# A change to a kernel

A Trainium2 kernel in Tile for eight cores. Each change is traced through the code before it is run; then its result is given, and at the end why.

## The reference

~~~python
import numpy as np
import jax
import jax.numpy as jnp
def _softmax(x, axis=-1):
    return jax.nn.softmax(x, axis=axis)
def _gelu(x):
    return jax.nn.gelu(x, approximate=True)
def _silu(x):
    return jax.nn.silu(x)
def _sigmoid(x):
    return jax.nn.sigmoid(x)
def _layernorm(x, axis=-1, eps=1e-05):
    m = jnp.mean(x, axis=axis, keepdims=True)
    v = jnp.var(x, axis=axis, keepdims=True)
    return (x - m) / jnp.sqrt(v + eps)
def _scatter_add(tgt, idx, src, axis=0):
    return tgt.at[idx].add(src)
def _segment_sum(src, seg, n):
    return jax.ops.segment_sum(src, seg, n)
kernel_name = 'mk_macaron_d1_jaxref_r4_a2a419'
def setup_float32(seed: int=0):
    np.random.seed(seed)
    _w = jnp.asarray
    def _L0_attn_setup():
        import jax, jax.numpy as jnp
        import numpy as np
        D_MODEL = 256
        N_HEADS = 16
        HEAD_DIM = D_MODEL // N_HEADS
        ROPE_THETA = 10000.0
        def _rope_cache(seq_len, head_dim, dtype, theta=ROPE_THETA):
            half = head_dim // 2
            inv_freq = 1.0 / theta ** (jnp.arange(half, dtype=jnp.float32) / half)
            t = jnp.arange(seq_len, dtype=jnp.float32)
            freqs = jnp.outer(t, inv_freq)
            emb = jnp.concatenate([freqs, freqs], axis=-1)
            return (jnp.cos(emb).astype(dtype), jnp.sin(emb).astype(dtype))
        def _rotate_half(x):
            d = x.shape[-1]
            x1, x2 = (x[..., :d // 2], x[..., d // 2:])
            return jnp.concatenate([-x2, x1], axis=-1)
        def _apply_rope(x, cos, sin):
            return x * cos + _rotate_half(x) * sin
        key = jax.random.key(0)
        ks = jax.random.split(key, 9)
        B, L, D = (2, 512, D_MODEL)
        s = 1.0 / np.sqrt(D)
        return {'x': jax.random.normal(ks[0], (B, L, D), dtype=jnp.float32), 'Wq': jax.random.normal(ks[1], (D, D), dtype=jnp.float32) * s, 'bq': jnp.zeros((D,), dtype=jnp.float32), 'Wk': jax.random.normal(ks[2], (D, D), dtype=jnp.float32) * s, 'bk': jnp.zeros((D,), dtype=jnp.float32), 'Wv': jax.random.normal(ks[3], (D, D), dtype=jnp.float32) * s, 'bv': jnp.zeros((D,), dtype=jnp.float32), 'Wo': jax.random.normal(ks[4], (D, D), dtype=jnp.float32) * s, 'bo': jnp.zeros((D,), dtype=jnp.float32)}
    _L0_attn_in = _L0_attn_setup()
    def _L0_ffn_setup():
        import jax, jax.numpy as jnp
        import numpy as np
        NUM_EXPERTS = 8
        TOP_K = 2
        key = jax.random.key(0)
        ks = jax.random.split(key, 4)
        B, S, H, F = (4, 1024, 256, 1024)
        x = jax.random.normal(ks[0], (B, S, H), dtype=jnp.float32)
        router_w = jax.random.normal(ks[1], (H, NUM_EXPERTS), dtype=jnp.float32) * 0.02
        w1 = jax.random.normal(ks[2], (H, F), dtype=jnp.float32) * 0.02
        b1 = jnp.zeros((F,), dtype=jnp.float32)
        w2 = jax.random.normal(ks[3], (F, H), dtype=jnp.float32) * 0.02
        b2 = jnp.zeros((H,), dtype=jnp.float32)
        return {'x': x, 'router_w': router_w, 'w1': w1, 'b1': b1, 'w2': w2, 'b2': b2}
    _L0_ffn_in = _L0_ffn_setup()
    _d = {'L0_attn_x': _L0_attn_in['x'], 'L0_attn_Wq': _L0_attn_in['Wq'], 'L0_attn_bq': _L0_attn_in['bq'], 'L0_attn_Wk': _L0_attn_in['Wk'], 'L0_attn_bk': _L0_attn_in['bk'], 'L0_attn_Wv': _L0_attn_in['Wv'], 'L0_attn_bv': _L0_attn_in['bv'], 'L0_attn_Wo': _L0_attn_in['Wo'], 'L0_attn_bo': _L0_attn_in['bo'], 'L0_ffn_router_w': _L0_ffn_in['router_w'], 'L0_ffn_w1': _L0_ffn_in['w1'], 'L0_ffn_b1': _L0_ffn_in['b1'], 'L0_ffn_w2': _L0_ffn_in['w2'], 'L0_ffn_b2': _L0_ffn_in['b2']}
    _x0 = _d['L0_attn_x']
    _d['L0_attn_x'] = jax.random.normal(jax.random.fold_in(jax.random.key(0), 1), (4, 2048, 256), dtype=_x0.dtype)
    del _x0
    return _d
def reference_float32(L0_attn_x, L0_attn_Wq, L0_attn_bq, L0_attn_Wk, L0_attn_bk, L0_attn_Wv, L0_attn_bv, L0_attn_Wo, L0_attn_bo, L0_ffn_router_w, L0_ffn_w1, L0_ffn_b1, L0_ffn_w2, L0_ffn_b2):
    def _L0_attn_ref(x, Wq, bq, Wk, bk, Wv, bv, Wo, bo):
        import jax, jax.numpy as jnp
        import numpy as np
        D_MODEL = 256
        N_HEADS = 16
        HEAD_DIM = D_MODEL // N_HEADS
        ROPE_THETA = 10000.0
        def _rope_cache(seq_len, head_dim, dtype, theta=ROPE_THETA):
            half = head_dim // 2
            inv_freq = 1.0 / theta ** (jnp.arange(half, dtype=jnp.float32) / half)
            t = jnp.arange(seq_len, dtype=jnp.float32)
            freqs = jnp.outer(t, inv_freq)
            emb = jnp.concatenate([freqs, freqs], axis=-1)
            return (jnp.cos(emb).astype(dtype), jnp.sin(emb).astype(dtype))
        def _rotate_half(x):
            d = x.shape[-1]
            x1, x2 = (x[..., :d // 2], x[..., d // 2:])
            return jnp.concatenate([-x2, x1], axis=-1)
        def _apply_rope(x, cos, sin):
            return x * cos + _rotate_half(x) * sin
        B, L, D = x.shape
        H, Hd = (N_HEADS, HEAD_DIM)
        scale = Hd ** (-0.5)
        def proj(W, b):
            return (x @ W.T + b).reshape(B, L, H, Hd).transpose(0, 2, 1, 3)
        q = proj(Wq, bq)
        k = proj(Wk, bk)
        v = proj(Wv, bv)
        cos, sin = _rope_cache(L, Hd, x.dtype)
        q = _apply_rope(q, cos, sin)
        k = _apply_rope(k, cos, sin)
        scores = jnp.einsum('bhqd,bhkd->bhqk', q, k) * scale
        attn = jax.nn.softmax(scores, axis=-1)
        ctx = jnp.einsum('bhqk,bhkd->bhqd', attn, v)
        ctx = ctx.transpose(0, 2, 1, 3).reshape(B, L, D)
        return ctx @ Wo.T + bo
    def _L0_ffn_ref(x, router_w, w1, b1, w2, b2):
        import jax, jax.numpy as jnp
        import numpy as np
        NUM_EXPERTS = 8
        TOP_K = 2
        B, S, H = x.shape
        xt = x.reshape(-1, H)
        router_logits = jnp.matmul(xt, router_w)
        router_probs = jax.nn.softmax(router_logits, axis=-1)
        top_k_probs, top_k_indices = jax.lax.top_k(router_probs, TOP_K)
        top_k_probs = top_k_probs / jnp.sum(top_k_probs, axis=-1, keepdims=True)
        one_hot = jax.nn.one_hot(top_k_indices, NUM_EXPERTS, dtype=xt.dtype)
        combine = jnp.einsum('tk,tke->te', top_k_probs, one_hot)
        expert_out = jnp.matmul(jax.nn.gelu(jnp.matmul(xt, w1) + b1), w2) + b2
        out = expert_out * jnp.sum(combine, axis=-1, keepdims=True)
        return out.reshape(B, S, H)
    x = L0_attn_x
    x = x + 0.5 * _L0_ffn_ref(_layernorm(x, axis=-1), L0_ffn_router_w, L0_ffn_w1, L0_ffn_b1, L0_ffn_w2, L0_ffn_b2)
    x = x + _L0_attn_ref(_layernorm(x, axis=-1), L0_attn_Wq, L0_attn_bq, L0_attn_Wk, L0_attn_bk, L0_attn_Wv, L0_attn_bv, L0_attn_Wo, L0_attn_bo)
    x = x + 0.5 * _L0_ffn_ref(_layernorm(x, axis=-1), L0_ffn_router_w, L0_ffn_w1, L0_ffn_b1, L0_ffn_w2, L0_ffn_b2)
    return x
_drawn_inputs = setup_float32
def setup_float32(seed=0):
    import zlib
    import numpy as np
    out = dict(_drawn_inputs(seed))
    spreads = {'L0_attn_bq': (0.0, 0.8),
     'L0_attn_bk': (0.0, 0.8),
     'L0_attn_bv': (0.0, 0.1),
     'L0_attn_bo': (0.0, 0.1),
     'L0_ffn_b1': (0.0, 0.1),
     'L0_ffn_b2': (0.0, 0.1)}
    factors = {'L0_ffn_router_w': 8.0}
    for name, (base, spread) in spreads.items():
        noise = np.random.default_rng([zlib.crc32(name.encode()), seed]).standard_normal(out[name].shape)
        drawn = base * np.exp(spread * noise) if base else spread * noise
        out[name] = jnp.asarray(drawn.astype(out[name].dtype))
    for name, factor in factors.items():
        out[name] = (out[name] * factor).astype(out[name].dtype)
    return out
def setup_inputs():
    return {k: jnp.asarray(v).astype(jnp.bfloat16) for k, v in setup_float32(0).items()}
def reference(**inputs):
    out = reference_float32(**{k: v.astype(jnp.float32) for k, v in inputs.items()})
    return jax.tree.map(lambda v: v.astype(jnp.bfloat16), out)
~~~

## The kernel

This version passes the check below. Parts that the changes do not touch are left out, as marked.

~~~python
import numpy as np
import ml_dtypes
import concourse.bass as bass
import concourse.tile as tile
from concourse import mybir
from concourse.libnrt import PhysicalAddress, logical_to_physical_core_id
from concourse.kernels.custom_comms.operand import get_peer_info
ACT = mybir.ActivationFunctionType
ALU = mybir.AluOpType
AX = mybir.AxisListType
F32 = mybir.dt.float32
BF = mybir.dt.bfloat16
ET = mybir.EngineType
P = 128
D = 256
NH = 16
NT = 8
CT = 4
CW = CT * P
NF = 8
SCALE = 0.25
EPS = 1e-5
GC0 = 0.7978845608028654
GC1 = 0.044715
HOLD = 1.001
def input_shard_spec():
    return {"L0_attn_x": (("core_a", "core_b"), "hbm", None)}
def _constants():
# ... lines 29 to 38 left out
    ident = np.eye(P, dtype=np.float32).astype(ml_dtypes.bfloat16)
# ... lines 40 to 57 left out
def kernel(tc, ins, outs):
# ... lines 59 to 63 left out
    x_in = ins["L0_attn_x"][0].rearrange("(p n) d -> p n d", n=NT)
    out_view = outs[0].rearrange("b (h p n) d -> (b h) p n d", h=2, n=NT)
    import contextlib
    with contextlib.ExitStack() as es:
        cp = es.enter_context(tc.sbuf_pool(name="const", bufs=1))
        wp = es.enter_context(tc.sbuf_pool(name="work", bufs=2))
        ptp = es.enter_context(tc.sbuf_pool(name="pt", bufs=6))
        ps_s = es.enter_context(tc.psum_pool(name="ps_s", bufs=3))
        ps_a = es.enter_context(tc.psum_pool(name="ps_a", bufs=1))
        ps_m = es.enter_context(tc.psum_pool(name="ps_m", bufs=1))
        def ctile(shape, dt, name):
            return cp.tile(shape, dt, name=name, tag=name)
        def pmisc(shape, dt, name):
            return ps_m.tile(shape, dt, name=name, tag="misc")
        def pacc(shape, dt, name):
            return ps_a.tile(shape, dt, name=name, tag="acc")
        def pbig(shape, dt, name):
            return ps_s.tile(shape, dt, name=name, tag="s")
        xp = [ctile([P, CT, D], BF, f"x{c}") for c in range(2)]
        wraw = {k: ctile([P, 2, D], BF, f"raw{k}") for k in ("Wk", "Wq", "Wv", "Wo")}
        mats = ctile([P, 2 * P + 68], BF, "mats")
        ident, fold, sel = mats[:, 0:P], mats[:, P : 2 * P], mats[:, 2 * P :]
# ... lines 86 to 91 stand in the diff
        def wview(k):
            return ins[k].rearrange("(c p) f -> p c f", p=P)
        nc.sync.dma_start(out=xp[0][:, 0:2, :], in_=x_in[:, 0:2, :])
        nc.scalar.dma_start(out=xp[0][:, 2:4, :], in_=x_in[:, 2:4, :])
        nc.sync.dma_start(out=mats[:], in_=d_mats[:, :])
        nc.scalar.dma_start(out=wraw["Wk"][:], in_=wview("L0_attn_Wk"))
        nc.sync.dma_start(out=wraw["Wq"][:], in_=wview("L0_attn_Wq"))
        nc.scalar.dma_start(out=w1[:], in_=wview("L0_ffn_w1"))
        nc.sync.dma_start(out=b1r[:], in_=ins["L0_ffn_b1"][:].rearrange("(t p) -> t p", p=P))
        nc.sync.dma_start(out=rw[:], in_=wview("L0_ffn_router_w"))
        nc.sync.dma_start(out=xp[1][:], in_=x_in[:, CT:, :])
        nc.sync.dma_start(out=w2[:], in_=wview("L0_ffn_w2"))
        nc.sync.dma_start(out=wraw["Wv"][:], in_=wview("L0_attn_Wv"))
        nc.sync.dma_start(out=wraw["Wo"][:], in_=wview("L0_attn_Wo"))
        nc.sync.dma_start(out=rope[:], in_=d_table[bass.ds(pid * P, P), :])
        for i, k in enumerate(["L0_ffn_b2", "L0_attn_bq", "L0_attn_bk", "L0_attn_bv", "L0_attn_bo"]):
            nc.gpsimd.dma_start(out=rows[0:1, i, :], in_=ins[k][:].unsqueeze(0))
        warm = ctile([P, CW], BF, "warm")
        nc.vector.memset(warm[:], 0.0)
        ones = ctile([1, CW], BF, "ones")
        nc.vector.memset(ones[:], 1.0)
        nhalf = ctile([P, CT], F32, "nhalf")
        nc.gpsimd.memset(nhalf[:], -0.5)
        va = [ctile([P, CT, NH, 32], BF, f"va{c}") for c in range(4)]
        kT = [ctile([P, 4, CW], BF, f"kT{c}") for c in range(4)]
        qT = [ctile([P, 4, CW], BF, f"qT{c}") for c in range(2)]
        b1 = ctile([P, NF], F32, "b1")
        wT = {}
        bqk = {k: ctile([P, 4], F32, f"P{k}") for k in ("bq", "bk")}
        bvb = ctile([P, D], F32, "bvb")
        x1 = [ctile([P, CT, D], F32, f"x1_{c}") for c in range(2)]
# ... lines 123 to 162 stand in the diff
                    nc.tensor.matmul(lp[:, t, :], lhsT=xnT[:, c, t * P : (t + 1) * P], rhs=rw[:, c, :],
                                     start=(c == 0), stop=(c == 1))
            m = wp.tile([P, CT, 1], F32, name=f"rm{tag}", tag="rm")
            l = wp.tile([P, CT, 8], F32, name=f"rl{tag}", tag="rl")
            nc.vector.tensor_reduce(m[:, :n], lp[:, :n], axis=AX.X, op=ALU.max)
            nc.vector.tensor_tensor(l[:, :n], lp[:, :n], m[:, :n].to_broadcast([P, n, 8]), op=ALU.subtract)
            return l
        def router_exp(l, n, tag):
            e = wp.tile([P, CT, 8], F32, name=f"re{tag}", tag="re")
            nc.scalar.activation(e[:, :n], l[:, :n], ACT.Exp)
            return e
        def router_w(e, n, tag):
            z = wp.tile([P, CT, 1], F32, name=f"rz{tag}", tag="rz")
            top = wp.tile([P, CT, 8], F32, name=f"rt{tag}", tag="rt")
            w = wp.tile([P, CT, 1], F32, name=f"rw{tag}", tag="rwt", bufs=4)
            nc.vector.tensor_reduce(z[:, :n], e[:, :n], axis=AX.X, op=ALU.add)
            nc.vector.reciprocal(z[:, :n], z[:, :n])
            nc.vector.tensor_tensor(e[:, :n], e[:, :n], z[:, :n].to_broadcast([P, n, 8]), op=ALU.mult)
            for t in range(n):
                nc.vector.max(top[:, t, :], e[:, t, :])
            nc.vector.tensor_tensor(z[:, :n], top[:, :n, 0:1], top[:, :n, 1:2], op=ALU.add)
            nc.vector.reciprocal(z[:, :n], z[:, :n])
            nc.vector.tensor_tensor(top[:, :n, 0:2], top[:, :n, 0:2], z[:, :n].to_broadcast([P, n, 2]), op=ALU.mult)
            nc.vector.scalar_tensor_tensor(w[:, :n], top[:, :n, 0:1], 0.0, top[:, :n, 1:2], op0=ALU.add, op1=ALU.add)
# ... lines 187 to 255 stand in the diff
            for i in range(2):
                for o in range(2):
                    nc.tensor.transpose(ps[:, i, o * P : (o + 1) * P], wraw[k][:, o, i * P : (i + 1) * P], ident)
            if k in ("Wk", "Wq"):
                t = ctile([P, 2, NH, 32], BF, f"T{k}")
                v = ps[:].rearrange("p c (h d) -> p c h d", d=16)
                nc.scalar.copy(t[:, :, :, 0:16], v)
                nc.scalar.activation(t[:, :, :, 16:24], v[:, :, :, 8:16], ACT.Copy, scale=-1.0)
                nc.scalar.copy(t[:, :, :, 24:32], v[:, :, :, 0:8])
            else:
                t = ctile([P, 2, D], BF, f"T{k}")
                nc.vector.tensor_copy(t[:], ps[:])
            wT[k] = t
        def prep_bias_rows():
            for i, k in ((1, "bq"), (2, "bk")):
                t = ctile([1, NH, 32], BF, f"T{k}")
                v = rows[0:1, i, :].rearrange("p (h d) -> p h d", d=16)
                nc.gpsimd.tensor_copy(t[:, :, 0:16], v)
                nc.gpsimd.tensor_scalar(t[:, :, 16:24], v[:, :, 8:16], -1.0, None, op0=ALU.mult)
                nc.gpsimd.tensor_copy(t[:, :, 24:32], v[:, :, 0:8])
                wT[k] = t
        def prep_bias():
            ps = pacc([P, 8 + D], F32, "bps")
            for i, k in ((0, "bq"), (1, "bk")):
                for g in range(4):
                    nc.tensor.matmul(ps[:, 4 * i + g : 4 * i + g + 1], lhsT=wT[k][0:1, 4 * g : 4 * g + 4, :],
                                     rhs=ones[0:1, 0:1], start=True, stop=True)
            nc.tensor.matmul(ps[:, 8:], lhsT=ones[0:1, :P], rhs=rows[0:1, 3, :], start=True, stop=True)
            def evacuate():
                nc.vector.tensor_copy(bqk["bq"][:], ps[:, 0:4])
# ... lines 286 to 321 stand in the diff
                                         start=(i == 0), stop=(i == 1))
# ... lines 323 to 329 stand in the diff
                (recv,) = cc.sems
                for arm in tc.SwitchCoreId([ET.Pool], n=128):
                    peer_pid, rid, mask = _route(arm, (arm.logical % 8) ^ 1)
                    cc.remote_dma(kT[2 + c][:], kT[c][:], remote_sem=recv, pid=peer_pid, routing_id=rid, dma_engine_mask=mask)
                    cc.remote_dma(va[2 + c][:], va[c][:], remote_sem=recv, pid=peer_pid, routing_id=rid, dma_engine_mask=mask)
# ... lines 335 to 340 stand in the diff
                for arm in tc.SwitchCoreId([ET.Pool, ET.SP], n=128):
                    rank = arm.logical % 8
                    if rank == 0:
                        total = 0
                        for r in range(1, 8):
                            src = PhysicalAddress.from_phys(
                                logical_to_physical_core_id(arm.logical + r, arm.pa.node_id), node_id=arm.pa.node_id)
# ... lines 348 to 356 stand in the diff
                                      dma_engine_mask=mask)
        def mk_batches():
            out = []
            def seg(name, q0, n, kts, partial):
                m = 512 // n
                for g in range(4):
                    for i in range(0, len(kts), m):
                        out.append(dict(seg=name, q0=q0, n=n, g=g, kts=kts[i : i + m], first=i == 0,
                                        last=i + m >= len(kts), partial=partial))
# ... lines 366 to 371 left out
            for k, b in enumerate(out):
# ... lines 373 to 393 left out
        def emit_pv(b):
            n, g = b["n"], b["g"]
            if b["first"]:
                acc_now[0] = ps_a.tile([P, CW], F32, name=f"acc{b['id']}", tag="acc")
            acc = acc_now[0]
            for m, kt in enumerate(b["kts"]):
                kc, kk = divmod(kt, CT)
                for j in range(4):
                    nc.tensor.matmul(acc[32 * j : 32 * j + 32, :n], lhsT=va[kc][:, kk, 4 * g + j, :],
                                     rhs=b["p"][j // 2][:, j % 2, m * n : (m + 1) * n],
                                     start=(b["first"] and m == 0), stop=(b["last"] and m == len(b["kts"]) - 1),
                                     tile_position=(0, 32 * j))
            if not b["last"]:
                return None
            with tc.high_priority():
# ... lines 409 to 411 left out
                if b["partial"] == 1:
                    nc.vector.tensor_tensor(part[g][:], acc[:], part[g][:], op=ALU.add)
                    return None
                fin = wp.tile([P, CW], BF, name=f"fin{b['id']}", tag="fin", bufs=4)
                if b["partial"] == 2:
                    nc.vector.tensor_tensor(fin[:], acc[:], part[g][:], op=ALU.add)
                else:
# ... lines 419 to 424 stand in the diff
            ctx = ctx_of[t0]
            yield 99
            ps = pmisc([P, n, 68], F32, f"nz{name}{g}")
            for t in range(n):
                nc.tensor.matmul(ps[:, t, :], lhsT=fin[:, t * P : (t + 1) * P], rhs=sel, start=True, stop=True)
            rec = recs[:, g, t0 : t0 + n, :]
            nc.vector.reciprocal(rec, ps[:, :, 64:68])
            nc.vector.tensor_tensor(
# ... lines 433 to 476 stand in the diff
                yield from ffn2_mm(ps[:], hT, t)
                nc.vector.scalar_tensor_tensor(y[:, t, :], ps[:], w[:, t, :], x2[:, t0 + t, :],
                                               op0=ALU.mult, op1=ALU.add)
                yield 99
# ... lines 481 to 501 stand in the diff
            exchange(1)
            for g in range(4):
# ... lines 504 to 564 stand in the diff
                yield from k_group(0, 1, an, pmisc)
                yield from q_group(0, 1, an, pmisc)
                yield from k_group(0, 2, an, pmisc)
                yield from k_group(0, 3, an, pmisc)
                exchange(0)
                yield from q_group(0, 2, an, pmisc)
# ... lines 571 to 586 stand in the diff
                        queue.pop(0)
            def pump_norm():
                if norms and safe[0] and next(norms[0], None) is None:
# ... lines 590 to 592 left out
            for k, b in enumerate(batches):
                if k > 0:
# ... lines 595 to 612 stand in the diff
                if not safe[0]:
                    pump(1)
            while queue:
                pump(1000)
~~~

## The check

Each version is built for the chip and then run in the instruction-level simulator with its race detector on. The run must end, and the outputs must be finite and agree with the reference within bounds. A version can fail by a data race, a semaphore race, a deadlock, NaN or inf, wrong values, a read of memory that it has not written, or a refusal by the build. The simulator fills memory that was never written with NaN and refuses most reads of bytes that still belong to an earlier tile. Tile gives a tile its slot at its first write; tiles of one tag take their slots in the order in which the code first writes them, while other ready work may be reordered; a deadlock over slots is found when the kernel is built.

## Change 1, to the kernel above

~~~diff
--- before.py
+++ after.py
@@ -86,6 +86,7 @@
         w1 = ctile([P, 2, 1024], BF, "w1")
         w2 = ctile([P, NF, D], BF, "w2")
         b1r = ctile([NF, P], BF, "b1r")
+        blk = ctile([NF, NF, P], BF, "blk")
         rw = ctile([P, 2, 8], BF, "rw")
         rope = ctile([P, 1024], F32, "rope")
         rows = ctile([1, 5, D], BF, "rows")
@@ -123,40 +124,54 @@
         x2 = ctile([P, NT, D], F32, "x2")
         part = [ctile([P, CW], F32, f"part{g}") for g in range(4)]
         recs = ctile([P, 4, NT, 4], F32, "recs")
-        def ln_stats(src, n, tag, before=None):
+        def ln_pair_stats(src, a, b, mv, st, tag):
+            r = wp.tile([P, 2], F32, name=f"rs{tag}{a}", tag="rs", bufs=6)
+            for t in range(a, b):
+                nc.vector.bn_stats(st[:, t, :], src[:, t, :])
+            for t in range(a, b):
+                nc.vector.bn_aggr(mv[:, t, :], st[:, t, :])
+            nc.gpsimd.tensor_scalar(r[:, : b - a], mv[:, a:b, 1], EPS, None, op0=ALU.add)
+            nc.gpsimd.tensor_tensor(r[:, : b - a], r[:, : b - a], nhalf[:, : b - a], op=ALU.pow)
+            return r
+        def ln_pair_norm(src, dst, a, b, mv, r, eng):
+            for t in range(a, b):
+                eng.tensor_scalar(dst[:, t, :], src[:, t, :], mv[:, t, 0:1], r[:, t - a : t - a + 1],
+                                  op0=ALU.subtract, op1=ALU.mult)
+        def ln_gen(src, dst, n, tag, before=None, pool_first=False):
             st = wp.tile([P, CT, 6], F32, name=f"st{tag}", tag="st")
             mv = wp.tile([P, CT, 2], F32, name=f"mv{tag}", tag="mv")
-            rs = {}
+            rs = []
             for a in range(0, n, 2):
                 b = min(a + 2, n)
-                r = wp.tile([P, 2], F32, name=f"rs{tag}{a}", tag="rs", bufs=6)
-                for t in range(a, b):
-                    if before is not None:
+                if before is not None:
+                    for t in range(a, b):
                         before(t)
-                for t in range(a, b):
-                    nc.vector.bn_stats(st[:, t, :], src[:, t, :])
-                for t in range(a, b):
-                    nc.vector.bn_aggr(mv[:, t, :], st[:, t, :])
-                nc.gpsimd.tensor_scalar(r[:, : b - a], mv[:, a:b, 1], EPS, None, op0=ALU.add)
-                nc.gpsimd.tensor_tensor(r[:, : b - a], r[:, : b - a], nhalf[:, : b - a], op=ALU.pow)
-                for t in range(a, b):
-                    rs[t] = r[:, t - a : t - a + 1]
-            return mv, rs
-        def ln_norm(src, dst, n, stats):
-            mv, rs = stats
-            for t in range(n):
-                nc.vector.tensor_scalar(dst[:, t, :], src[:, t, :], mv[:, t, 0:1], rs[t], op0=ALU.subtract, op1=ALU.mult)
-        def layernorm(src, dst, n, tag):
-            ln_norm(src, dst, n, ln_stats(src, n, tag))
-        def transposed(src, n, tag, pool=None, copy=None):
+                rs.append(ln_pair_stats(src, a, b, mv, st, tag))
+                if a == 0 and pool_first:
+                    ln_pair_norm(src, dst, a, b, mv, rs[0], nc.gpsimd)
+                yield 99
+            for i, a in enumerate(range(0, n, 2)):
+                if not (a == 0 and pool_first):
+                    ln_pair_norm(src, dst, a, min(a + 2, n), mv, rs[i], nc.vector)
+                    yield 99
+        def layernorm(*args, **kw):
+            run(ln_gen(*args, **kw))
+        def transpose_gen(src, n, tag, out, pool=None, copy=None):
             w = n * P
             dst = wp.tile([P, 2, w], BF, name=f"tT{tag}", tag=f"tT{n}")
             ps = (pool or pmisc)([P, 2, w], BF, f"tp{tag}")
             for t in range(n):
+                if t == 2:
+                    yield HOLD
                 for c in range(2):
                     nc.tensor.transpose(ps[:, c, t * P : (t + 1) * P], src[:, t, c * P : (c + 1) * P], ident)
             (copy or nc.vector.tensor_copy)(dst[:], ps[:])
-            return dst
+            out.append(dst)
+            yield 99
+        def transposed(*args, **kw):
+            out = []
+            run(transpose_gen(*args, out, **kw))
+            return out[0]
         def router_mm(xnT, n, tag, lp):
             for t in range(n):
                 for c in range(2):
@@ -187,69 +202,77 @@
             nc.vector.tensor_scalar(w[:, :n], w[:, :n], 0.5, None, op0=ALU.mult)
             return w
         def ffn2_mm(ps, hT, t):
+            nc.tensor.matmul(ps, lhsT=ones[:, :P], rhs=rows[0:1, 0, :], start=True, stop=False)
             for f in range(NF):
-                nc.tensor.matmul(ps, lhsT=hT[:, f, t * P : (t + 1) * P], rhs=w2[:, f, :], start=(f == 0), stop=False)
-                if f % 2 == 1:
+                nc.tensor.matmul(ps, lhsT=hT[:, f, t * P : (t + 1) * P], rhs=w2[:, f, :], start=False, stop=(f == NF - 1))
+                if f % 2 == 1 and f < NF - 1:
                     yield HOLD
-            nc.tensor.matmul(ps, lhsT=ones[:, :P], rhs=rows[0:1, 0, :], start=False, stop=True)
         def run(gen):
             for _ in gen:
                 pass
-        def hidden_direct(xnT, n, tag):
+        def hidden_direct(xnT, tag, after):
+            hT = wp.tile([P, NF, CW], BF, name=f"hT{tag}", tag="hT4", bufs=2)
+            for f0 in range(0, NF, 2):
+                ps = pbig([P, 2, CW], F32, f"hp{tag}{f0}")
+                for a in range(2):
+                    for c in range(2):
+                        nc.tensor.matmul(ps[:, a, :], lhsT=w1[:, c, (f0 + a) * P : (f0 + a + 1) * P], rhs=xnT[:, c, :],
+                                         start=(c == 0), stop=(c == 1))
+                for a in range(2):
+                    nc.scalar.activation(hT[:, f0 + a, :], ps[:, a, :], ACT.Gelu_apprx_tanh, bias=b1[:, f0 + a : f0 + a + 1])
+                after(f0, hT)
+            return hT
+        def hidden_last(make_xnT, tag):
+            hT = wp.tile([P, NF, P], BF, name=f"hT{tag}", tag="hT1", bufs=1)
+            ps = pbig([P, 2, 4, P], F32, f"hp{tag}")
+            for a in range(2):
+                nc.tensor.matmul(ps[:, a], lhsT=b1r[:], rhs=blk[:, 4 * a : 4 * a + 4, :], start=True, stop=False)
+            xnT = make_xnT()
+            for f in range(NF):
+                for c in range(2):
+                    nc.tensor.matmul(ps[:, f // 4, f % 4, :], lhsT=w1[:, c, f * P : (f + 1) * P], rhs=xnT[:, c, :],
+                                     start=False, stop=(c == 1 and f % 4 == 3))
+            def gelu():
+                for a in range(2):
+                    nc.scalar.activation(hT[:, 4 * a : 4 * a + 4, :], ps[:, a], ACT.Gelu_apprx_tanh)
+            return hT, xnT, gelu
+        def hidden_tanh(xnT, n, tag, out):
             w = n * P
             hT = wp.tile([P, NF, w], BF, name=f"hT{tag}", tag=f"hT{n}", bufs=2 if n == 4 else 1)
             k = 512 // w
-            for f0 in range(0, NF, 2 * k):
-                ps = pbig([P, 2, k, w], F32, f"hp{tag}{f0}")
+            s = 2 * k
+            npair = NF // s
+            for p in range(npair + 1):
+                cur = hT[:, p * s : (p + 1) * s, :] if p < npair else None
+                old = hT[:, (p - 1) * s : p * s, :] if p > 0 else None
                 for a in range(2):
-                    for b in range(k):
-                        f = f0 + a * k + b
-                        for c in range(2):
-                            nc.tensor.matmul(ps[:, a, b, :], lhsT=w1[:, c, f * P : (f + 1) * P], rhs=xnT[:, c, :],
+                    if cur is not None:
+                        f0 = p * s + a * k
+                        ps = pmisc([P, k, w], F32, f"hp{tag}{f0}")
+                        mms = [(b, c) for b in range(k) for c in range(2)]
+                        for i, (b, c) in enumerate(mms):
+                            if i == len(mms) // 2:
+                                yield HOLD
+                            nc.tensor.matmul(ps[:, b, :], lhsT=w1[:, c, (f0 + b) * P : (f0 + b + 1) * P], rhs=xnT[:, c, :],
                                              start=(c == 0), stop=(c == 1))
-                for a in range(2):
-                    for b in range(k):
-                        f = f0 + a * k + b
-                        nc.scalar.activation(hT[:, f, :], ps[:, a, b, :], ACT.Gelu_apprx_tanh, bias=b1[:, f : f + 1])
-            return hT
-        def hidden_tanh(xnT, n, tag, out):
-            w = n * P
-            hT = wp.tile([P, NF, w], BF, name=f"hT{tag}", tag=f"hT{n}", bufs=2 if n == 4 else 1)
-            u = hT
-            k = 512 // w
-            s = 2 * k
-            th = {}
-            def tanh_part(f0):
-                v = wp.tile([P, s, w], BF, name=f"gv{tag}{f0}", tag="gv")
-                uu = u[:, f0 : f0 + s, :]
-                nc.vector.tensor_tensor(v[:], uu, uu, op=ALU.mult)
-                nc.vector.tensor_scalar(v[:], v[:], GC1, 1.0, op0=ALU.mult, op1=ALU.add)
-                nc.vector.tensor_tensor(v[:], v[:], uu, op=ALU.mult)
-                th[f0] = v
-            def finish_part(f0):
-                t = wp.tile([P, s, w], BF, name=f"gt{tag}{f0}", tag="gt")
-                nc.scalar.activation(t[:], th[f0][:], ACT.Tanh, scale=GC0)
-                nc.vector.tensor_scalar(t[:], t[:], 1.0, 0.5, op0=ALU.add, op1=ALU.mult)
-                nc.vector.tensor_tensor(hT[:, f0 : f0 + s, :], t[:], u[:, f0 : f0 + s, :], op=ALU.mult)
-            pend = None
-            for f0 in range(0, NF, k):
-                ps = pmisc([P, k, w], F32, f"hp{tag}{f0}")
-                for b in range(k):
-                    f = f0 + b
-                    for c in range(2):
-                        nc.tensor.matmul(ps[:, b, :], lhsT=w1[:, c, f * P : (f + 1) * P], rhs=xnT[:, c, :],
-                                         start=(c == 0), stop=(c == 1))
-                nc.vector.tensor_tensor(u[:, f0 : f0 + k, :], ps[:],
-                                        b1[:, f0 : f0 + k].unsqueeze(2).to_broadcast([P, k, w]), op=ALU.add)
-                if f0 % s == s - k:
-                    if pend is not None:
-                        finish_part(pend)
-                    pend = f0 + k - s
-                    tanh_part(pend)
-                yield 199
-            yield 199
-            finish_part(pend)
-            yield 99
+                        nc.vector.tensor_tensor(hT[:, f0 : f0 + k, :], ps[:],
+                                                b1[:, f0 : f0 + k].unsqueeze(2).to_broadcast([P, k, w]), op=ALU.add)
+                    else:
+                        yield 99
+                    if old is not None and a == 0:
+                        nc.vector.tensor_scalar(v[:], v[:], GC1, 1.0, op0=ALU.mult, op1=ALU.add)
+                        nc.vector.tensor_tensor(v[:], v[:], old, op=ALU.mult)
+                    if old is not None and a == 1:
+                        th = wp.tile([P, s, w], BF, name=f"gt{tag}{p}", tag="gt")
+                        nc.scalar.activation(th[:], v[:], ACT.Tanh, scale=GC0)
+                    if cur is not None and a == 1:
+                        v = wp.tile([P, s, w], BF, name=f"gv{tag}{p}", tag="gv")
+                        nc.gpsimd.tensor_tensor(v[:], cur, cur, op=ALU.mult)
+                    yield 99
+                if old is not None:
+                    nc.vector.tensor_scalar(th[:], th[:], 1.0, 0.5, op0=ALU.add, op1=ALU.mult)
+                    nc.vector.tensor_tensor(old, th[:], old, op=ALU.mult)
+                yield 99
             out.append(hT)
         def prep_weight(k, pool, eng):
             ps = pool([P, 2, D], BF, f"wps{k}")
@@ -286,36 +309,42 @@
                 nc.vector.tensor_copy(bqk["bk"][:], ps[:, 4:8])
                 nc.vector.tensor_copy(bvb[:], ps[:, 8:])
             return evacuate
+        def proj_mm(w, g, xnT, ps):
+            for i in range(2):
+                nc.tensor.matmul(ps[:], lhsT=wT[w][:, i, 4 * g : 4 * g + 4, :], rhs=xnT[:, i, :],
+                                 start=(i == 0), stop=(i == 1))
+                if i == 0:
+                    yield HOLD
         def k_group(c, g, xnT, pool):
             ps = pool([P, CW], F32, f"pk{c}{g}")
-            for i in range(2):
-                nc.tensor.matmul(ps[:], lhsT=wT["Wk"][:, i, 4 * g : 4 * g + 4, :], rhs=xnT[:, i, :],
-                                 start=(i == 0), stop=(i == 1))
+            yield from proj_mm("Wk", g, xnT, ps)
             nc.vector.scalar_tensor_tensor(kT[c][:, g, :], ps[:], bqk["bk"][:, g : g + 1],
                                            rope[:, c * CW : (c + 1) * CW], op0=ALU.add, op1=ALU.mult)
-            yield 199
-        def q_group_a(c, g, xnT, pool):
+            yield 99
+        def q_group_a(c, g, xnT, pool, out):
             ps = pool([P, CW], F32, f"pq{c}{g}")
-            for i in range(2):
-                nc.tensor.matmul(ps[:], lhsT=wT["Wq"][:, i, 4 * g : 4 * g + 4, :], rhs=xnT[:, i, :],
-                                 start=(i == 0), stop=(i == 1))
+            yield from proj_mm("Wq", g, xnT, ps)
             r = wp.tile([P, CW], BF, name=f"rp{c}{g}", tag="rp")
             nc.vector.scalar_tensor_tensor(r[:], ps[:], bqk["bq"][:, g : g + 1],
                                            rope[:, c * CW : (c + 1) * CW], op0=ALU.add, op1=ALU.mult)
-            return r
+            out.append(r)
         def q_group_b(c, g, r, pool, copy):
             ps = pool([P, CW], F32, f"pf{c}{g}")
             nc.tensor.matmul(ps[:], lhsT=fold, rhs=r[:], start=True, stop=True)
             copy(qT[c][:, g, :], ps[:])
         def q_group(c, g, xnT, pool):
-            r = q_group_a(c, g, xnT, pool)
-            yield 199
-            q_group_b(c, g, r, pool, nc.vector.tensor_copy)
-            yield 199
+            out = []
+            yield from q_group_a(c, g, xnT, pool, out)
+            yield 99
+            yield 99
+            q_group_b(c, g, out[0], pool, nc.vector.tensor_copy)
+            yield 99
         def v_proj(c, xnT, pools):
             for t0, pool in ((0, pools[0]), (2, pools[1])):
                 ps = pool([P, 2, D], F32, f"pv{c}{t0}")
                 for b in range(2):
+                    if b == 1:
+                        yield HOLD
                     t = t0 + b
                     for i in range(2):
                         nc.tensor.matmul(ps[:, b, :], lhsT=xnT[:, i, t * P : (t + 1) * P], rhs=wT["Wv"][:, i, :],
@@ -323,7 +352,7 @@
                 for b in range(2):
                     nc.vector.tensor_tensor(va[c][:, t0 + b, :, 0:16], ps[:, b, :].rearrange("p (h d) -> p h d", d=16),
                                             bvb[:].rearrange("p (h d) -> p h d", d=16), op=ALU.add)
-                yield 199
+                yield 99
         def exchange(c):
             with tc.collective(replica_groups=[list(range(8))], shared_outs=[kT[2 + c][:], va[2 + c][:]], sems=1,
                                alternate_barrier_sems=True) as cc:
@@ -335,6 +364,7 @@
                     n = 2 * bin(mask).count("1")
                     cc.wait_inc(recv, n, acquire=[kT[2 + c][:], va[2 + c][:]])
         def gather(y, rbuf, t0, n):
+            nc.sync.dma_start(out=out_view[0][:, t0 : t0 + n, :], in_=y[:])
             with tc.collective(replica_groups=[list(range(8))], shared_outs=[rbuf[:]], sems=1,
                                alternate_barrier_sems=True) as cc:
                 (recv,) = cc.sems
@@ -348,9 +378,7 @@
                             total += bin(get_peer_info(src, arm.pa).peer_dma_mask).count("1")
                         cc.wait_entry_barrier(synchronizes=[])
                         cc.wait_inc(recv, total, acquire=[rbuf[:]])
-                        nc.sync.dma_start(out=out_view[0][:, t0 : t0 + n, :], in_=y[:])
-                        for r in range(1, 8):
-                            nc.sync.dma_start(out=out_view[r][:, t0 : t0 + n, :], in_=rbuf[:, r - 1])
+                        nc.sync.dma_start(out=out_view[1:8, :, t0 : t0 + n, :].rearrange("r p n d -> p r n d"), in_=rbuf[:])
                     else:
                         peer_pid, rid, mask = _route(arm, 0)
                         cc.remote_dma(rbuf[:, rank - 1], y[:], remote_sem=recv, pid=peer_pid, routing_id=rid,
@@ -419,6 +447,7 @@
                     nc.vector.tensor_copy(fin[:, :n], acc[:, :n])
                 return fin
         ctx_of = {}
+        done_g = {}
         def norm_gen(fin, t0, n, g, name):
             if g == 0:
                 ctx_of[t0] = wp.tile([P, n, D], BF, name=f"ctx{name}", tag=f"ctx{n}", bufs=1)
@@ -433,44 +462,53 @@
                 ctx[:, :, g * 64 : (g + 1) * 64].rearrange("p t (j d) -> p t j d", d=16),
                 ps[:, :, 0:64].rearrange("p t (j d) -> p t j d", d=16),
                 rec.unsqueeze(3).to_broadcast([P, n, 4, 16]), op=ALU.mult)
-            yield 99
-        def finish_gen(t0, n, direct, rbuf):
+            done_g[t0] = done_g.get(t0, 0) + 1
+        def warm_up(ps, n):
+            for i in range(n):
+                nc.tensor.matmul(ps[:], lhsT=warm[:, :P], rhs=warm[:], start=True, stop=True)
+        def finish_gen(t0, n, last, rbuf):
             tag = f"q{t0}"
-            ctx = ctx_of[t0]
-            cT = transposed(ctx, n, f"c{tag}")
-            yield 99
+            out = []
+            yield from transpose_gen(ctx_of[t0], n, f"c{tag}", out)
+            cT = out[0]
             for a in range(0, n, 2):
                 k = min(2, n - a)
                 ps = pmisc([P, k, D], F32, f"po{tag}{a}")
                 for b in range(k):
                     t = a + b
+                    nc.tensor.matmul(ps[:, b, :], lhsT=ones[:, :P], rhs=rows[0:1, 4, :], start=True, stop=False)
                     for i in range(2):
                         nc.tensor.matmul(ps[:, b, :], lhsT=cT[:, i, t * P : (t + 1) * P], rhs=wT["Wo"][:, i, :],
-                                         start=(i == 0), stop=False)
-                    nc.tensor.matmul(ps[:, b, :], lhsT=ones[:, :P], rhs=rows[0:1, 4, :], start=False, stop=True)
+                                         start=False, stop=(i == 1))
+                    if b < k - 1:
+                        yield HOLD
                 T = t0 + a
                 nc.vector.tensor_tensor(x2[:, T : T + k, :], ps[:], x1[T // CT][:, T % CT : T % CT + k, :], op=ALU.add)
                 yield 99
             src = x2[:, t0 : t0 + n, :]
             xn = wp.tile([P, n, D], BF, name=f"xn{tag}", tag=f"xn{n}", bufs=2 if n == 4 else 1)
-            layernorm(src, xn, n, tag)
-            yield 99
-            yield 99
-            if n > 2:
-                yield 99
-            xnT = transposed(xn, n, tag)
-            yield 99
-            lp = pmisc([P, CT, 8], F32, f"lp{tag}")
-            l = router_mm(xnT, n, tag, lp)
-            yield 99
-            e = router_exp(l, n, tag)
-            w = router_w(e, n, tag)
-            if direct:
-                hT = hidden_direct(xnT, n, tag)
+            yield from ln_gen(src, xn, n, tag)
+            yield 99
+            if last:
+                hT, xnT, gelu = hidden_last(lambda: transposed(xn, n, tag), tag)
+                lp = pmisc([P, CT, 8], F32, f"lp{tag}")
+                l = router_mm(xnT, n, tag, lp)
+                e = router_exp(l, n, tag)
+                gelu()
+                w = router_w(e, n, tag)
             else:
-                o = []
-                yield from hidden_tanh(xnT, n, tag, o)
-                hT = o[0]
+                out = []
+                yield from transpose_gen(xn, n, tag, out)
+                xnT = out[0]
+                lp = pmisc([P, CT, 8], F32, f"lp{tag}")
+                l = router_mm(xnT, n, tag, lp)
+                yield 99
+                yield 99
+                e = router_exp(l, n, tag)
+                out = []
+                yield from hidden_tanh(xnT, n, tag, out)
+                hT = out[0]
+                w = router_w(e, n, tag)
             y = wp.tile([P, n, D], BF, name=f"y{tag}", tag=f"y{tag}", bufs=1)
             for t in range(n):
                 ps = pmisc([P, D], F32, f"fp{tag}{t}")
@@ -481,21 +519,23 @@
             gather(y, rbuf, t0, n)
         def chunk1_gen(hT, wl):
             w = wl[0]
+            pss = {}
             for t0 in range(0, CT, 2):
                 ps = pmisc([P, 2, D], F32, f"fpB{t0}")
                 for b in range(2):
                     yield from ffn2_mm(ps[:, b, :], hT, t0 + b)
+                    if b == 0:
+                        yield HOLD
                 for b in range(2):
                     nc.vector.scalar_tensor_tensor(x1[1][:, t0 + b, :], ps[:, b, :], w[:, t0 + b, :], xp[1][:, t0 + b, :],
                                                    op0=ALU.mult, op1=ALU.add)
                 yield 99
-            xn = wp.tile([P, CT, D], BF, name="anB", tag="xn4")
-            layernorm(x1[1], xn, CT, "aB")
-            yield 99
-            yield 99
-            yield 99
-            an = transposed(xn, CT, "aB")
-            yield 99
+            xn = wp.tile([P, CT, D], BF, name="anB", tag="xn4", bufs=2)
+            yield from ln_gen(x1[1], xn, CT, "aB", pool_first=True)
+            yield 99
+            out = []
+            yield from transpose_gen(xn, CT, "aB", out)
+            an = out[0]
             for g in range(4):
                 yield from k_group(1, g, an, pmisc)
             yield from v_proj(1, an, (pmisc, pmisc))
@@ -504,61 +544,77 @@
                 yield from q_group(1, g, an, pmisc)
         rbufs = {t0: ctile([P, 7, n, D], BF, f"rbuf{t0}") for t0, n in ((0, 4), (4, 2), (6, 1), (7, 1))}
         with tc.manual_schedule(engines={ET.PE, ET.Activation, ET.DVE, ET.Pool}):
-            wps = pbig([P, 2, CW], F32, "warmps")
-            for i in range(10):
-                nc.tensor.matmul(wps[:, i % 2, :], lhsT=warm[:, :P], rhs=warm[:], start=True, stop=True)
+            wps = pacc([P, CW], F32, "warmps")
+            warm_up(wps, 12)
             b1ps = pmisc([P, NF], BF, "b1ps")
             nc.tensor.transpose(b1ps[:], b1r[:], ident[:NF, :NF])
             nc.scalar.copy(b1[:], b1ps[:])
-            xn = wp.tile([P, CT, D], BF, name="xnA", tag="xn4")
+            xn = wp.tile([P, CT, D], BF, name="xnA", tag="xn4", bufs=2)
             layernorm(xp[0], xn, CT, "A")
             prep_bias_rows()
+            nc.gpsimd.tensor_copy(blk[:], ident[0:NF, 0:NF].unsqueeze(2).to_broadcast([NF, NF, P]))
             for c in range(2):
                 nc.gpsimd.memset(va[c][:, :, :, 16:32], 1.0)
             prep_weight("Wk", pbig, None)
             prep_weight("Wq", pbig, None)
-            xnT = transposed(xn, CT, "A", pbig)
+            xnT = transposed(xn, CT, "A", pool=pbig)
+            warm_up(wps, 4)
             lp = pmisc([P, CT, 8], F32, "lpA")
             l = router_mm(xnT, CT, "A", lp)
             e = router_exp(l, CT, "A")
             evacuate = prep_bias()
-            hA = hidden_direct(xnT, CT, "A")
-            w = router_w(e, CT, "A")
-            evacuate()
-            xnB = wp.tile([P, CT, D], BF, name="xnB", tag="xn4")
-            layernorm(xp[1], xnB, CT, "B")
             pair = pbig([P, 2, CW], F32, "fpA01")
-            pss = [pair[:, 0, :D], pair[:, 1, :D], pmisc([P, D], F32, "fpA2")[:], pacc([P, D], F32, "fpA3")[:]]
-            for t in range(CT):
-                nc.tensor.matmul(pss[t], lhsT=ones[:, :P], rhs=rows[0:1, 0, :], start=True, stop=False)
-            for f in range(NF):
-                if f == NF - 1:
-                    xnTB = transposed(xnB, CT, "B", pbig, nc.scalar.copy)
+            pss = [pair[:, 0, :D], pair[:, 1, :D]]
+            def ffn2_f(f, hT):
                 for t in range(CT):
-                    nc.tensor.matmul(pss[t], lhsT=hA[:, f, t * P : (t + 1) * P], rhs=w2[:, f, :],
+                    nc.tensor.matmul(pss[t], lhsT=hT[:, f, t * P : (t + 1) * P], rhs=w2[:, f, :],
                                      start=False, stop=(f == NF - 1))
+            def after(f0, hT):
+                if f0 == 2:
+                    nonlocal_w.append(router_w(e, CT, "A"))
+                    evacuate()
+                    layernorm(xp[1], xnB, CT, "B", pool_first=True)
+                    prep_weight("Wv", pmisc, None)
+                    prep_weight("Wo", pmisc, None)
+                    pss.extend([pmisc([P, D], F32, "fpA2")[:], pacc([P, D], F32, "fpA3")[:]])
+                    for t in range(CT):
+                        nc.tensor.matmul(pss[t], lhsT=ones[:, :P], rhs=rows[0:1, 0, :], start=True, stop=False)
+                if f0 >= 4:
+                    for f in (f0 - 4, f0 - 3):
+                        ffn2_f(f, hT)
+            nonlocal_w = []
+            xnB = wp.tile([P, CT, D], BF, name="xnB", tag="xn4", bufs=2)
+            hA = hidden_direct(xnT, "A", after)
+            w = nonlocal_w[0]
+            ffn2_f(4, hA)
+            ffn2_f(5, hA)
+            ffn2_f(6, hA)
+            xnTB = transposed(xnB, CT, "B", pool=pbig, copy=nc.scalar.copy)
+            ffn2_f(7, hA)
             def residual(t):
                 nc.vector.scalar_tensor_tensor(x1[0][:, t, :], pss[t], w[:, t, :], xp[0][:, t, :],
                                                op0=ALU.mult, op1=ALU.add)
             xn = wp.tile([P, CT, D], BF, name="anA", tag="anA", bufs=1)
-            stats = ln_stats(x1[0], CT, "aA", residual)
-            ln_norm(x1[0], xn, CT, stats)
-            hB = hidden_direct(xnTB, CT, "B")
-            prep_weight("Wv", pacc, None)
-            an = transposed(xn, CT, "aA", pmisc)
-            r0 = q_group_a(0, 0, an, pbig)
+            layernorm(x1[0], xn, CT, "aA", before=residual, pool_first=True)
+            hB = hidden_direct(xnTB, "B", lambda f0, hT: None)
+            dummy = wp.tile([P, 1], F32, name="dummy", tag="dummy", bufs=1)
+            nc.scalar.activation(dummy[:], nhalf[:, 0:1], ACT.Exp)
+            an = transposed(xn, CT, "aA", pool=pmisc)
+            r0 = []
+            run(q_group_a(0, 0, an, pbig, r0))
             run(k_group(0, 0, an, pbig))
-            q_group_b(0, 0, r0, pmisc, nc.scalar.copy)
+            q_group_b(0, 0, r0[0], pmisc, nc.scalar.copy)
             emit_qk(batches[0])
             emit_exp(batches[0])
             run(v_proj(0, an, (pmisc, pacc)))
             def router_b_gen():
                 lp = pmisc([P, CT, 8], F32, "lpB")
                 l = router_mm(xnTB, CT, "B", lp)
-                yield 199
+                yield 99
+                yield 99
                 e = router_exp(l, CT, "B")
+                yield 99
                 wB.append(router_w(e, CT, "B"))
-                prep_weight("Wo", pmisc, None)
                 yield 99
             wB = []
             def start_gen():
@@ -571,16 +627,11 @@
                 yield from q_group(0, 3, an, pmisc)
             queue = [start_gen(), router_b_gen(), chunk1_gen(hB, wB)]
             safe = [True]
-            skip = [0]
             def pump(budget):
-                if skip[0]:
-                    skip[0] -= 1
-                    return
                 while queue and budget > 0:
                     try:
                         cost = next(queue[0])
                         safe[0] = cost != HOLD
-                        skip[0] = 1 if cost == 199 else 0
                         budget -= cost
                     except StopIteration:
                         safe[0] = True
@@ -595,18 +646,19 @@
                     emit_exp(b)
                 if k + 1 < len(batches):
                     emit_qk(batches[k + 1])
-                pump(2)
+                pump(1)
                 fin = emit_pv(b)
                 if fin is not None:
                     t0, n = seg_t[b["seg"]]
                     norms.append(norm_gen(fin, t0, n, b["g"], f"n{t0}"))
                     if b["g"] == 3:
                         def late(t0=t0, n=n, direct=(t0 == 7)):
-                            for _ in range(3):
+                            while done_g.get(t0, 0) < 4:
                                 yield 99
+                            yield 99
                             yield from finish_gen(t0, n, direct, rbufs[t0])
                         queue.append(late())
-                pump(2)
+                pump(1)
                 pump_norm()
             while norms:
                 pump_norm()
~~~

### Trace

1. The hunks, in order.
 - `blk` adds a [8, 8, 128] bf16 constant, 2048 bytes per partition.
 - Layernorm becomes `ln_gen` (tags st, mv, rs), and Pool may normalise the first pair.
 - `transpose_gen` adds a HOLD at t == 2.
 - `ffn2_mm` issues the bias matmul first.
 - `hidden_direct` gains `after`. `hidden_last` (tag hT1, one two-bank PSUM tile) is new. `hidden_tanh` is re-pipelined, with the square on Pool.
 - `proj_mm`, the q/k groups and `v_proj` gain HOLDs.
 - `gather` moves the y store ahead of the collective and merges seven stores into one.
 - `norm_gen` counts `done_g` and drops its last yield. `finish_gen` and `chunk1_gen` are re-stepped.
 - The opening moves `pair`, Wv and Wo, and adds `dummy`. `skip` goes, and `pump(2)` becomes `pump(1)`.

2. Bias in `hidden_last`. `lhsT=b1r[:]` is [8, 128] and rhs is [8, 4, 128]. `blk[k, f, j]` = identity[k, f], so the product is b1[f] on every column. Each start=True writes all 512 columns of its own bank, and later matmuls use start=False, so they add. The two tile halves are two banks. Pool writes `blk` in the opening from `ident`, in SBUF, long before this read. The values are right.

3. `hidden_tanh`, n = 4: k=1, s=2, npair=4.
 - At p=0, v0 = u². At p=1, a=0, v0 becomes (GC1·u²+1)·u. At a=1, `th` reads v0 before the name `v` is rebound to v1. Then `old` = (th+1)·0.5·old.
 - At p=4 `cur` is None and only the old half runs.
 - n=2 gives npair=2, and n=1 gives npair=1 with s=8. Each v is 2 KiB.
 - Pool's multiply has SBUF operands only, as the Trainium skill's GPSIMD page requires.

4. Opening PSUM. Does `pair` block a later "s" tile?
 - First writes run Wk, Wq, tpA, hp0, hp2, pair, hp4, hp6, tpB. `pair` lives until `residual(1)`, after tpB.
 - A strict three-slot ring would hand tpB the slot of `pair`. Slots come from a free pool instead: hp4 and hp6 take slots freed by hp0 and hp2, and tpB takes hp4's after its gelus. No cycle.
 - Misc runs b1ps, lpA, Wv, Wo, fpA2, and each is evacuated before the next is written. `evacuate()` reads bps before fpA3 takes acc.
 - ffn2 order is f = 0,1 at f0=4, then 2,3 at f0=6, then 4 to 7. Each is after its gelu, and the bias start is first.

5. Could a norm take the single misc slot while a generator holds it?
 - `safe[0] = cost != HOLD` blocks `pump_norm`.
 - Mid-tile yields in `transpose_gen`, `ffn2_mm`, between b=0 and b=1 in chunk1, in `proj_mm`, `v_proj`, the po loop and `hidden_tanh` are all HOLD. Every 99 comes after the evacuation. `hidden_last` yields nowhere.
 - Two groups in one bank (chunk1, po, v) finish one after the other, so the second start clears only finished bits.

6. Pace: each iteration makes two one-step pumps.
 - k_group(0,1) takes pumps 1-2 and q_group(0,1) takes 3-6, with `q_group_b` on the sixth. Assuming the first segment has four key tiles per group, batch 4 is emitted at k=3 after exactly six pumps.
 - k2 is 7-8, k3 is 9-10 and q2 is 11-14. Batch 8 at k=7 has 14. q3 ends at 18 and batch 12 has 22.

7. Chunk 1 pace.
 - Router B is 19-22. The two ffn2 pairs are 8 each, to 38. ln is 3, one more yield, transpose 2: 44. The k groups reach 52 and v 56. Exchange follows at 57, and q ends at 72.
 - The segment list is left out. Under the old pace kT[1] group 0 came near pump 36, so batch 16 (30 pumps) could not use it. Sixteen batches against the peer's first chunk put the first chunk-1 key at batch 32, with 62 pumps. qT[1] is due near batch 64. The order is inferred, and under it all writes precede reads.

8. `ctx1` has one buffer for t0=6 and t0=7. Does norm 7 g0 write it before finish 6 transposes it?
 - With segments in `rbufs` order, finish(0) has 57 steps, batches 65 to 93. Segment 4 ends at K=95, its last norm completes at K+1, and finish(4) starts at K+2.
 - finish(4) has 1+1+2+2+1+1+2+15+8 = 33 steps and ends in the first pump of K+18. Its ffn2 HOLDs block norm 6 g3 at K+16 and K+17.
 - At K+18 the queue falls through to late(6), whose 99 makes it safe. The norm yields there and computes at K+19. late(6) yields once in K+20, then transposes ctx in its second pump.
 - Norm 7 g0 is appended in K+20 and writes at K+21. The order holds by one batch.

9. Other late tags. hT1 is used by finish 6 and then by finish 7, which follow each other in the queue. fin has four buffers; g1 of segment 6 waits from K+9 to K+11 and drains before g2. `while done_g.get(t0, 0) < 4` yields 99, so it never blocks the norms. After the loop, norms drain before `pump(1000)`.

10. `gather`. The y store now runs on all cores, to `out_view[0]` of the core's own output. Non-zero ranks wrote no output before, and core 0 collects remote rows in `rbuf`, which implies local outputs. Rank 0's own store touches index 0 and the merged store 1:8, so they are disjoint. The merged source is [P, 7, n, D] with partitions in dim 0, as the Trainium skill's DMA page demands, and the destination matches. The merged store still follows `cc.wait_inc(recv, total, acquire=[rbuf[:]])`.

11. Space. Constants sum to about 132,088 bytes, work tiles about 60,000, and pt about 12,288 if its tiles are 2 KiB. That is near 204,400 of about 212,800, and `blk` is counted.

12. Remaining reads. `xnB` and `nonlocal_w` are bound before `hidden_direct` calls `after`. `dummy` is write-only and its source `nhalf` was memset. wB is filled before chunk1_gen starts. Pool's `ln_pair_norm` uses SBUF fp32 scalars.

13. Weighing. No printed line gives a certain fault. The riskiest access is norm 7 g0's write of the single `ctx1` buffer, closed by `while done_g.get(t0, 0) < 4` with the one-step pump count. Next is the just-in-time qT write at pump 6. If the unseen segment order differed, a deadlock or unwritten read would come first. The forecast is a pass.

Verdict before the run: it passes the check (chance of passing: 77 in 100).

### Result

The version passed the check.

## Why change 1 passed

A near version produced NaN or inf:

~~~text
concourse.bass_interp.WorkerFailure: Worker process crashed during simulation: 1 (exit code 1), 2 (exit code 1), 3 (exit code 1), 4 (exit code 1), 5 (exit code 1), 6 (exit code 1), 7 (exit code 1), 8 (exit code 1)
Worker 1 raised bass_rust.NonfiniteError: tpcq0_2469 has 32768 nan elements, 25%
(The other workers' errors are in this exception's `raised`, and on stderr.)
~~~

From that version to this one (the hunks that bear on the fault; 4 others are left out):

~~~diff
--- before.py
+++ after.py
@@ -449,4 +448,5 @@
                 return fin
         ctx_of = {}
+        done_g = {}
         def norm_gen(fin, t0, n, g, name):
             if g == 0:
@@ -463,5 +463,5 @@
                 ps[:, :, 0:64].rearrange("p t (j d) -> p t j d", d=16),
                 rec.unsqueeze(3).to_broadcast([P, n, 4, 16]), op=ALU.mult)
-            yield 99
+            done_g[t0] = done_g.get(t0, 0) + 1
         def warm_up(ps, n):
             for i in range(n):
@@ -653,5 +654,6 @@
                     if b["g"] == 3:
                         def late(t0=t0, n=n, direct=(t0 == 7)):
-                            yield 99
+                            while done_g.get(t0, 0) < 4:
+                                yield 99
                             yield 99
                             yield from finish_gen(t0, n, direct, rbufs[t0])
~~~

The tight place is the hand-off from `norm_gen` to `finish_gen`. `norm_gen` for g = 3 writes the last 64 columns of `ctx`, and `transpose_gen(ctx_of[t0], ...)` reads all 256. Tile's dependencies follow the order in which the code emits instructions, so a transpose emitted first has no write to wait for. In this version `done_g[t0]` rises only after the multiply into `ctx` is emitted, and `while done_g.get(t0, 0) < 4` holds `late` until all four are out.

The near `late` had only two fixed `yield 99`. With `late` at the head of the queue, batch K spends the first, and `pump_norm` takes norm g3 only to its opening yield. Batch K+1 spends the second, and its second pump emits transposes up to HOLD, which shuts norms out until the remaining transposes are emitted too.

The message fits: `tpcq0` is [128, 2, 512], 131072 elements, and one missing group is 64 x 512 = 32768, exactly 25%. That g = 3 is the missing group is likely; the message does not name it. The rule, that a generator must not emit a read before the write it needs, comes from the code; the NaN fill comes from the check.

On a chip. No chip run of this version is shown, and a pass in the simulator leaves that open.

The trace in hindsight. The forecast was right. Step 8 decided it: it has the last norm complete at K+1 and the finish start at K+2, which is the ordering the near run lacked, but it asks about `ctx1` reuse rather than a missing group. Step 13 is false in part: it has norm 7 g0's write closed by `while done_g.get(t0, 0) < 4` together with the one-step pump count. That loop only holds `finish_gen` for its own t0; nothing in it holds back norm 7, whose place comes from the pump count. The counts 57, 33, 72 and 132,088 recount correctly. Steps 6 to 8 rest on the left-out segment list. The pass settles, for the simulator, the doubts over `tpB`'s slot, qT at pump 6 and `ctx1`.

To carry over. When generators are re-paced, check that each consumer is gated on its producers having been emitted rather than on a fixed number of yields, and follow the case where a HOLD shuts the producer out.
